# A change to a kernel

A Trainium2 kernel in raw Bass. Each change is traced through the code before it is run; then its result is given, and at the end why.

## The inputs

From the reference program:

~~~python
kernel_name = 'mk_gps_d2_gnn_r8_18c931'
~~~

The reference program's inputs, by name, type and shape:

~~~text
x: float32 [6250, 256]
src: int32 [100000]
dst: int32 [100000]
edge_weight: float32 [100000]
L0_gnn_W_l: float32 [256, 256]
L0_gnn_b_l: float32 [256]
L0_gnn_W_r: float32 [256, 256]
L0_gnn_b_r: float32 [256]
L0_gnn_att: float32 [8, 32]
L0_gnn_bias: float32 [256]
L0_mix_Wq: float32 [256, 256]
L0_mix_bq: float32 [256]
L0_mix_Wk: float32 [256, 256]
L0_mix_bk: float32 [256]
L0_mix_Wv: float32 [256, 256]
L0_mix_bv: float32 [256]
L0_mix_Wfc: float32 [256, 256]
L0_mix_bfc: float32 [256]
L0_ffn_Wg: float32 [256, 8]
L0_ffn_bg: float32 [8]
L0_ffn_W1: float32 [8, 256, 512]
L0_ffn_b1: float32 [8, 512]
L0_ffn_W2: float32 [8, 512, 256]
L0_ffn_b2: float32 [8, 256]
L1_gnn_W1: float32 [256, 64]
L1_gnn_b1: float32 [64]
L1_gnn_W2: float32 [64, 256]
L1_gnn_b2: float32 [256]
L1_mix_w_qkv: float32 [256, 768]
L1_mix_b_qkv: float32 [768]
L1_mix_kln_g: float32 [32]
L1_mix_kln_b: float32 [32]
L1_mix_vln_g: float32 [32]
L1_mix_vln_b: float32 [32]
L1_mix_w1: float32 [256, 256]
L1_mix_b1: float32 [256]
L1_mix_w2: float32 [256, 256]
L1_mix_b2: float32 [256]
L1_ffn_gate_w: float32 [256, 8]
L1_ffn_gate_b: float32 [8]
L1_ffn_w1: float32 [8, 256, 1024]
L1_ffn_b1: float32 [8, 1024]
L1_ffn_w2: float32 [8, 1024, 256]
L1_ffn_b2: float32 [8, 256]
~~~

## The kernel

This version passes the check below. Parts that the changes do not touch are left out, as marked.

~~~python
from contextlib import ExitStack
import numpy as np
import concourse.bass as bass
from concourse import mybir
ALU = mybir.AluOpType
ACT = mybir.ActivationFunctionType
AX = mybir.AxisListType
F32 = mybir.dt.float32
BF16 = mybir.dt.bfloat16
I32 = mybir.dt.int32
U32 = mybir.dt.uint32
P = 128
N = 6250
D = 256
E = 100000
H = 8
HC = D // H
KC = D // P
# ... lines 19 to 21 left out
NT = (E + P - 1) // P
EP = NT * P
GS = 8
NG = (NT + NB - 1 + GS - 1) // GS
NG += NG % 2
NS = NG * GS
# ... lines 28 to 32 left out
LW = D + H
AW = D + H + 2
CH = P // H
CS = NS // CH
CL = CS * P
MASKED = -1.0e30
EPS = 1e-5
SLOPE = 0.2
# ... lines 41 to 56 left out
    def did(self, ins):
        ins.then_inc(self.sem, 1)
        self.n += 1
# ... lines 60 to 68 left out
def pipeline(eng, count, unroll, *stages):
    stages = [(stage + (count,))[0:3] for stage in stages]
    most = max(lag for lag, _, _ in stages)
    def emit(k):
        for lag, work, n in stages:
            if 0 <= k - lag < n:
                work(k - lag, (k - lag) % unroll, (k - lag) // unroll)
    first = -(-most // unroll) + 1
    last = min(n for _, _, n in stages) // unroll
    if last - first < 2:
        first = last = 0
    for k in range(first * unroll):
        emit(k)
    if last > first:
        with eng.Fori(first, last) as i:
            for j in range(unroll):
                for lag, work, _ in stages:
                    work(i * unroll + (j - lag), (j - lag) % unroll, i + (j - lag) // unroll)
    for k in range(last * unroll, count + most):
        emit(k)
def at_least(k, n):
    return not isinstance(k, int) or k >= n
# ... lines 91 to 96 left out
def edge_steps(nc, m, a):
    with ExitStack() as ctx:
        def sb(name, shape, dt=F32):
            return ctx.enter_context(nc.sbuf_tensor("es_" + name, shape, dt))
        def ps(name):
            return ctx.enter_context(nc.psum_tensor("es_" + name, [P, 512], F32))
# ... lines 103 to 110 left out
        ones = sb("ones", [1, P])
# ... lines 112 to 145 left out
        with nc.Block() as block:
            @block.sync
            def _(sp):
# ... lines 149 to 152 left out
                sp.dma_start(m.src_p[0:E].rearrange("(a n) -> a n", a=16), a["src"].rearrange("(a n) -> a n", a=16)).then_inc(copied, 16)
# ... lines 154 to 172 left out
                sp.dma_start(m.btab, m.btab_d[0:NS].rearrange("(a n) -> a n", a=1)).then_inc(stored, 16)
                sp.dma_start(m.stab, m.stab_d[0:NS].rearrange("(a n) -> a n", a=1)).then_inc(stored, 16)
# ... lines 175 to 193 left out
            def _(pool):
                nc.gpsimd.memset(m.ident[:, :], 0.0).then_inc(identset, 1)
# ... lines 196 to 340 left out
def project_nodes(nc, m, a):
    with ExitStack() as ctx:
        def sb(name, shape, dt=F32):
            return ctx.enter_context(nc.sbuf_tensor("pn_" + name, shape, dt))
# ... lines 345 to 353 left out
        attc = sb("attc", [P, KC])
        attm = sb("attm", [P, KC, H])
        attl = sb("attl", [P, KC, H])
# ... lines 357 to 361 left out
        names = ("weights masked attset folded foldedback var std "
                 "xn_ready xn_free xt_made xt_ready xt_bank xt_used xtst0 xtst1 xl_made xr_made xl_back xr_back "
                 "xlst0 xlst1 gram_made onesset chain consts").split()
        s = {n: m.sem("pn_" + n) for n in names}
        xt_stored, xl_stored = [s["xtst0"], s["xtst1"]], [s["xlst0"], s["xlst1"]]
        with nc.Block() as block:
            @block.sync
            def _(sp):
# ... lines 370 to 372 left out
                for out, w in ((bl[:, 0:D], "L0_gnn_b_l"), (br[:, 0:D], "L0_gnn_b_r")):
                    sp.dma_start(out, a[w].partition_broadcast(P)).then_inc(s["weights"], 16)
                for out, w in ((bcol[:, 0, :], "L0_gnn_b_l"), (bcol[:, 1, :], "L0_gnn_b_r")):
                    sp.dma_start(out, a[w].rearrange("(c p) -> p c", p=P), allow_slow_non_contiguous=True).then_inc(s["weights"], 16)
                sp.dma_start(attc[:, :], a["L0_gnn_att"].rearrange("h c -> (h c)").rearrange("(c p) -> p c", p=P), allow_slow_non_contiguous=True).then_inc(s["weights"], 16)
# ... lines 378 to 390 left out
            def _(pool):
                nc.gpsimd.memset(attm[:, :, :], 1.0).then_inc(s["masked"], 1)
                pool.wait_ge(s["masked"], 1)
                nc.gpsimd.affine_select(out=attm[:, :, :], in_=attm[:, :, :], compare_op=ALU.is_ge, fill=0.0, base=0,
                                        pattern=[[P, KC], [-HC, H]], channel_multiplier=1).then_inc(s["masked"], 1)
                pool.wait_ge(s["masked"], 2)
                nc.gpsimd.affine_select(out=attm[:, :, :], in_=attm[:, :, :], compare_op=ALU.is_ge, fill=0.0, base=HC - 1,
                                        pattern=[[-P, KC], [HC, H]], channel_multiplier=-1).then_inc(s["masked"], 1)
            @block.vector
            def _(dve):
                c = Chain(dve, s["chain"])
# ... lines 402 to 410 stand in the diff
                                                      ALU.mult, ALU.add))
                c.sync()
                nc.vector.memset(m.ones[:, :], 1.0).then_inc(s["attset"], 1)
                dve.wait_ge(s["folded"], 1)
                for w, (wt, bt) in enumerate(((wl, bl), (wr, br))):
                    for q in range(KC):
                        c.did(nc.vector.tensor_copy(wt[:, q, D:LW], bank[w][:, H * q:H * q + H]))
                    c.did(nc.vector.tensor_copy(bt[:, D:LW], bank[w][:, H * KC:H * KC + H]))
                c.sync()
# ... lines 420 to 429 left out
                def evacuate(k, u, r):
# ... lines 431 to 433 left out
                    nc.vector.tensor_tensor(xls[:, u, :], xl_ps[u][:, 0:LW], bl[:, :], ALU.add).then_inc(s["xl_back"], 1)
                    dve.wait_ge(s["xr_made"], k + 1)
                    nc.vector.tensor_tensor(xr[:, bass.ds(k, 1), :].rearrange("p a d -> p (a d)"), xr_ps[u][:, 0:LW], br[:, :],
# ... lines 437 to 443 left out
            def _(act):
                finish_stats(None, act, 1, nc, m, st, None, s["var"], s["std"])
                def evacuate(k, u, r):
# ... lines 447 to 450 left out
                    nc.scalar.copy(xt[:, u, :], xt_ps[u][:, 0:D]).then_inc(s["xt_ready"], 1)
                pipeline(act, NB, 2, (0, evacuate))
            @block.tensor
            def _(pe):
                pe.wait_ge(s["attset"], 1)
                for w, wt in enumerate((wlt, wrt)):
                    for q in range(KC):
                        for h in range(KC):
                            nc.tensor.matmul(bank[w][:, H * q:H * q + H], wt[:, h, q * P:(q + 1) * P], attl[:, h, :],
                                             start=(h == 0), stop=(h == KC - 1))
                    for h in range(KC):
                        last = nc.tensor.matmul(bank[w][:, H * KC:H * KC + H], bwide[:, w, h, :], attl[:, h, :],
# ... lines 463 to 465 left out
                def turn(k, u, r):
                    pe.wait_ge(s["xn_ready"], k + 1)
                    if at_least(k, 2):
                        pe.wait_ge(s["xt_ready"], k - 1)
                    for q in range(KC):
                        last = nc.tensor.transpose(xt_ps[u][:, q * P:(q + 1) * P], xn[:, u, q * P:(q + 1) * P], m.ident[:, :])
                    last.then_inc(s["xt_made"], 1)
                def project(k, u, r):
                    pe.wait_ge(s["xt_ready"], k + 1)
                    for out, w, made, back in ((xl_ps[u], wl, "xl_made", "xl_back"), (xr_ps[u], wr, "xr_made", "xr_back")):
                        if at_least(k, 2):
                            pe.wait_ge(s[back], k - 1)
                        for q in range(KC):
                            last = nc.tensor.matmul(out[:, 0:LW], xt[:, u, q * P:(q + 1) * P], w[:, q, :],
# ... lines 480 to 486 left out
                                                start=first, stop=final)
                    last.then_inc(s["gram_made"], 1)
                pe.wait_ge(s["onesset"], 1)
                pipeline(pe, NB, 2, (0, turn), (0, gram), (1, project))
def score_edges(nc, m, a):
    with ExitStack() as ctx:
        def sb(name, shape, dt=F32):
            return ctx.enter_context(nc.sbuf_tensor("se_" + name, shape, dt))
        def ps(name, shape, dt=F32):
# ... lines 496 to 532 stand in the diff
                for c in range(CH):
                    sp.dma_start(key[c * H:(c + 1) * H, :], kd[c].partition_broadcast(H)).then_inc(s["keys"], 16)
                def store(h, u, r):
                    sp.wait_ge(landed[u], 16 * HS * (r + 1))
                    sp.dma_start(m.xj_d[bass.ds(h, 1)].rearrange("a p n -> (a p) n"),
                                 half_of(u).rearrange("p k d -> p (k d)")).then_inc(stored[u], 16)
                pipeline(sp, 2 * NG, 4, (0, store))
                sp.wait_ge(s["keys"], 16 * CH)
                for u in range(4):
# ... lines 542 to 557 stand in the diff
                        dve.wait_ge(landed[v // 2], 16 * HS * (r + 1))
                    if v % GP == 0:
# ... lines 560 to 581 stand in the diff
                    u, g, half = v // GP, 2 * r + v // GP, (v % GP) // 2
# ... lines 583 to 595 stand in the diff
                    if v % 2:
# ... lines 597 to 606 stand in the diff
                    g = 2 * r + v // GP
                    pe.wait_ge(s["oht_ready"], 2 * g + (v % GP) // 2 + 1)
                    if at_least(q, 2):
                        pe.wait_ge(s["z_ready"], q - 1)
                    blocks = blocks_of(nc, m, mybir.EngineType.PE, q * 2, 2)
                    for i in range(2):
# ... lines 613 to 640 stand in the diff
            return ctx.enter_context(nc.sbuf_tensor("ne_" + name, shape, dt))
        small, lnw, empty = sb("small", [P, NS]), sb("lnw", [P, NS]), sb("empty", [P, NS])
        cols = sb("cols", [P, 4])
        cki, carry = sb("cki", [P, 1]), sb("carry", [P, 2])
        rows = sb("rows", [1, 6, P])
        bank = [ctx.enter_context(nc.psum_tensor(f"ne_bank{i}", [P, 512], F32)) for i in range(4)]
        s = {n: m.sem("ne_" + n) for n in "w ln logw turned back cols rowps rows colps exps exped unturned done chain".split()}
        key, run = m.big1[:, 0:CL], m.big1[:, CL:2 * CL + 1]
        al, top = m.big0[:, 0:CL], m.big0[:, CL:2 * CL]
        exv = m.ex[:, :].rearrange("p (c j h) -> p c j h", c=CH, h=H)
        NQ4 = CS // 4
        assert CS % 4 == 0
        with nc.Block() as block:
            @block.vector
            def _(dve):
                c = Chain(dve, s["chain"])
                V = nc.vector
                w = m.w[:, 0:NS]
# ... lines 659 to 667 left out
                c.did(V.memset(run[:, CL:CL + 1], 0.0))
                c.did(V.tensor_tensor(run[:, 1:CL], key[:, 1:CL], key[:, 0:CL - 1], ALU.is_equal))
                c.sync()
                c.did(V.tensor_scalar(run[:, 1:CL], run[:, 1:CL], -1.0, -MASKED, ALU.add, ALU.mult))
# ... lines 672 to 676 left out
                V.tensor_tensor(top.rearrange("p (j c h) -> p c j h", c=CH, h=H), exv,
                                lnw[:, :].rearrange("p (c j) -> p c j", c=CH).unsqueeze(3).to_broadcast([P, CH, CS, H]),
# ... lines 679 to 694 left out
                for turn, (out, forward) in enumerate(((top, True), (key, False))):
                    scan(out, forward, MASKED)
                    V.tensor_copy(cols[:, 0:1], out[:, CL - 1:CL] if forward else out[:, 0:1]).then_inc(s["cols"], 1)
                    dve.wait_ge(s["rowps"], turn + 1)
# ... lines 699 to 721 left out
                    dve.wait_ge(s["colps"], turn + 1)
# ... lines 723 to 741 left out
            def _(pe):
# ... lines 743 to 749 left out
                for turn in range(2):
                    pe.wait_ge(s["cols"], turn + 1)
# ... lines 752 to 754 left out
                    pe.wait_ge(s["rows"], turn + 1)
                    nc.tensor.matmul(bank[1][:, 0:1], rows[:, 2, :], m.ones[0:1, 0:1], start=True, stop=True).then_inc(s["colps"], 1)
                for q in range(NQ4):
                    if q >= 4:
                        pe.wait_ge(s["done"], q - 3)
                    pe.wait_ge(s["exped"], min(4, (512 * (q + 1) * 4 - 1) // CL + 1))
# ... lines 761 to 764 left out
def aggregate_edges(nc, m, a):
    with ExitStack() as ctx:
        def sb(name, shape, dt=F32):
            return ctx.enter_context(nc.sbuf_tensor("ae_" + name, shape, dt))
        v = sb("v", [P, 4, GS, AW])
        oh = sb("oh", [P, 2, GS, P])
# ... lines 771 to 774 left out
        s = {n: m.sem("ae_" + n) for n in "in0 in1 in2 in3 oh_apart oh_ready low_ready high_ready ex_ready summed added zeroed".split()}
        landed = [s[f"in{u}"] for u in range(4)]
        LOW = 1
# ... lines 778 to 783 left out
        with nc.Block() as block:
            @block.sync
            def _(sp):
                sp.wait_ge(s["zeroed"], 1)
                def load(g, w, r):
                    if at_least(g, 4):
                        sp.wait_ge(s["summed"], GS * (g - 3))
                    for i in range(2):
                        sp.dma_start(v[:, w, i * GS // 2:(i + 1) * GS // 2, 0:LW],
                                     m.xj_d[bass.ds(2 * g + i, 1)].rearrange("a p (k d) -> (a p) k d", d=LW)).then_inc(landed[w], 16)
                pipeline(sp, NG, U, (0, load))
            @block.scalar
            def _(act):
                def weights(g, w, r):
                    act.wait_ge(landed[w], 32 * (r + 1))
                    nc.scalar.copy(v[:, w, :, D:LW], exps(g, 0, GS)).then_inc(s["ex_ready"], 1)
                def one_hot(g, w, r):
                    if at_least(g, 2):
                        act.wait_ge(s["summed"], GS * (g - 1))
                    for k in range(GS):
                        nc.scalar.activation(oh[:, w % 2, k, :], m.iota[:, :], ACT.Abs, bias=m.dl[:, bass.ds(g * GS + k, 1)],
                                             scale=-1.0).then_inc(s["oh_apart"], 1)
                    act.wait_ge(s["oh_apart"], GS * (g + 1))
                    nc.scalar.activation(oh[:, w % 2, :, :], oh[:, w % 2, :, :], ACT.Relu, bias=m.ones[:, 0:1], scale=-1.0)\
                        .then_inc(s["oh_ready"], 1)
                pipeline(act, NG, U, (0, one_hot), (0, weights))
            @block.gpsimd
            def _(pool):
                def scale_high(g, w, r):
                    pool.wait_ge(landed[w], 32 * (r + 1))
                    x, ex = scaled(w, g, LOW, GS)
                    nc.gpsimd.tensor_tensor(x, x, ex, ALU.mult).then_inc(s["high_ready"], 1)
                pipeline(pool, NG, U, (0, scale_high))
            @block.vector
            def _(dve):
                V = nc.vector
                V.memset(v[:, :, :, LW:AW], 1.0).then_inc(s["zeroed"], 1)
                def prepare(g, w, r):
                    dve.wait_ge(landed[w], 32 * (r + 1))
                    x, ex = scaled(w, g, 0, LOW)
                    V.tensor_tensor(x, x, ex, ALU.mult).then_inc(s["low_ready"], 1)
# ... lines 825 to 838 left out
                dve.wait_ge(s["added"], NS)
                V.tensor_tensor(acc[:, :, :], acc[:, :, :], acc1[:, :, :], ALU.add)
            @block.tensor
            def _(pe):
                def total(g, w, r):
                    pe.wait_ge(s["oh_ready"], g + 1)
                    pe.wait_ge(s["ex_ready"], g + 1)
                    pe.wait_ge(s["low_ready"], g + 1)
                    for k in range(GS):
                        if k == LOW:
                            pe.wait_ge(s["high_ready"], g + 1)
                        if at_least(g, 1):
                            pe.wait_ge(s["added"], GS * (g - 1) + k + 1)
                        nc.tensor.matmul(bank[k][:, 0:AW], oh[:, w % 2, k, :], v[:, w, k, :], start=True, stop=True)\
                            .then_inc(s["summed"], 1)
# ... lines 854 to 866 left out
def load_expert_weights0(act, m, a, loaded):
# ... lines 868 to 873 left out
    act.dma_start(m.b1_0.rearrange("p e f -> p (e f)"), a["L0_ffn_b1"].rearrange("e f -> (e f)").partition_broadcast(P)).then_inc(loaded, 16)
# ... lines 875 to 877 left out
def finish_attention(nc, m, a):
    with ExitStack() as ctx:
        def sb(name, shape, dt=F32):
            return ctx.enter_context(nc.sbuf_tensor("fa_" + name, shape, dt))
# ... lines 882 to 886 left out
        bias, bfc = sb("bias", [P, D]), sb("bfc", [P, D])
# ... lines 888 to 896 left out
        with nc.Block() as block:
            @block.sync
            def _(sp):
# ... lines 900 to 904 left out
                sp.dma_start(bias[:, :], a["L0_gnn_bias"].partition_broadcast(P)).then_inc(s["weights"], 16)
                sp.dma_start(bfc[:, :], a["L0_mix_bfc"].partition_broadcast(P)).then_inc(s["weights"], 16)
# ... lines 907 to 917 left out
            def _(pool):
# ... lines 919 to 928 left out
                def add_bias(k, u, r):
# ... lines 930 to 932 left out
                    nc.gpsimd.tensor_tensor(xb[:, u % 2, :], xs[:, u, :], bias[:, :], ALU.add).then_inc(s["xb_ready"], 1)
                pipeline(pool, NB, 4, (0, add_bias))
            @block.vector
            def _(dve):
                c = Chain(dve, s["chain"])
                V = nc.vector
                V.tensor_scalar(m.tmp0[:, :], m.acc[:, :, LW], 1.0, None, ALU.add).then_inc(s["sqrt_in"], 1)
# ... lines 940 to 970 left out
                V.tensor_tensor(bias[:, :], bias[:, :], bank[4][:, 0:D], ALU.add).then_inc(s["m0_back"], 1)
# ... lines 972 to 1050 left out
def route(nc, m, a, layer):
    with ExitStack() as ctx:
        def sb(name, shape, dt=F32):
            return ctx.enter_context(nc.sbuf_tensor(f"r{layer}_" + name, shape, dt))
# ... lines 1055 to 1077 left out
        with nc.Block() as block:
            @block.sync
            def _(sp):
                w, b = (("L0_ffn_Wg", "L0_ffn_bg"), ("L1_ffn_gate_w", "L1_ffn_gate_b"))[layer]
                sp.dma_start(wg[:, :, :], a[w].rearrange("(c p) n -> p c n", p=P)).then_inc(s["weights"], 16)
                sp.dma_start(bg[:, :], a[b].partition_broadcast(P)).then_inc(s["weights"], 16)
# ... lines 1084 to 1090 left out
            def _(pool):
# ... lines 1092 to 1106 left out
                def dispatch(g, u, r):
                    if at_least(g, 2):
                        pool.wait_ge(sent[u], 16 * 7 * pairs * r)
                    for e in range(pairs):
                        nc.gpsimd.tensor_copy(didx[:, u, e, :], m.slots[:, e, bass.ds(g * 7, 7)]).then_inc(s["indexed"], 1)
                    pool.wait_ge(s["d_ready"], 7 * g + 7)
                    pool.sem_inc(s["issued"], 1)
                    if layer == 1:
                        pool.wait_ge(s["r_ready"], 7 * g + 7)
                        pool.sem_inc(s["issued"], 1)
                        pool.wait_ge(s["t_ready"], 2 * (g + 1))
                        pool.sem_inc(s["issued"], 1)
                    pool.wait_ge(s["indexed"], pairs * (g + 1))
                    pool.sem_inc(s["issued"], 1)
# ... lines 1121 to 1238 left out
            def _(act):
# ... lines 1240 to 1246 left out
                def evacuate(k, u, r):
# ... lines 1248 to 1250 left out
                    nc.scalar.copy(xt[:, u, :], bank[u][:, 0:D]).then_inc(s["xt_ready"], 1)
# ... lines 1252 to 1262 left out
            def _(pe):
                def turn(k, u, r):
                    pe.wait_ge(s["xn_ready"], k + 1)
                    if at_least(k, 4):
                        pe.wait_ge(s["xt_ready"], k - 3)
                    for q in range(KC):
                        last = nc.tensor.transpose(bank[u][:, q * P:(q + 1) * P], xn[:, u, q * P:(q + 1) * P], m.ident[:, :])
                    last.then_inc(s["xt_made"], 1)
# ... lines 1271 to 1285 left out
def experts0(nc, m, a):
    with ExitStack() as ctx:
        def sb(name, shape, dt=F32):
            return ctx.enter_context(nc.sbuf_tensor("e0_" + name, shape, dt))
# ... lines 1290 to 1300 left out
        with nc.Block() as block:
# ... lines 1302 to 1363 left out
            def _(pe):
                def turn(j, u, r):
                    pe.wait_ge(x_in[u], 16 * (r + 1))
                    if at_least(j, 2):
                        pe.wait_ge(s["xt_ready"], j - 1)
                    for c in range(KC):
                        last = nc.tensor.transpose(xt_ps[u][:, c * P:(c + 1) * P], xs[:, u, c * P:(c + 1) * P], m.ident[:, :])
                    last.then_inc(s["xt_made"], 1)
# ... lines 1372 to 1403 left out
def combine_and_project(nc, m, a):
    with ExitStack() as ctx:
        def sb(name, shape, dt=F32):
            return ctx.enter_context(nc.sbuf_tensor("cp_" + name, shape, dt))
        G = 7
        NGR = NB // G
        idx = sb("idx", [P, 2, 2, G], U32)
# ... lines 1411 to 1419 left out
        with nc.Block() as block:
            @block.gpsimd
            def _(pool):
                def gather(g, u, r):
                    if at_least(g, 2):
                        pool.wait_ge(y_in[u], 16 * G * 2 * r)
                        pool.wait_ge(s["used"], g - 1)
                    for e in range(2):
                        nc.gpsimd.tensor_copy(idx[:, u, e, :], m.back[:, e, bass.ds(g * G, G)]).then_inc(s["indexed"], 1)
                    pool.wait_ge(s["indexed"], 2 * (g + 1))
                    pool.sem_inc(s["issued"], 1)
                    for i in range(G):
                        for e in range(2):
                            nc.gpsimd.indirect_dma_start(y[:, u, e, i, :], None, m.y0_d,
                                                         bass.IndirectOffsetOnAxis(ap=idx[:, u, e, i:i + 1], axis=0))\
                                .then_inc(y_in[u], 16)
# ... lines 1436 to 1449 left out
            def _(dve):
# ... lines 1451 to 1486 left out
                def scale(g, u, r):
# ... lines 1488 to 1494 left out
            def _(act):
                def finish(g, u, r):
                    act.wait_ge(s["var"], g + 1)
                    nc.scalar.activation(group(m.tmp1, g), group(m.tmp0, g), ACT.Sqrt).then_inc(s["std"], 1)
                    for i in range(G):
# ... lines 1500 to 1505 left out
                        nc.scalar.copy(xt[:, i, :], bank[i % 4][:, 0:D]).then_inc(s["xt_ready"], 1)
                pipeline(act, NGR, 2, (0, finish))
            @block.tensor
            def _(pe):
                def turn(g, i):
                    k = g * G + i
                    pe.wait_ge(s["xn_ready"], k + 1)
                    if at_least(g, 1) or i >= 3:
                        pe.wait_ge(s["xt_ready"], k - 2)
                    for q in range(KC):
                        last = nc.tensor.transpose(bank[i % 4][:, q * P:(q + 1) * P], xn[:, i, q * P:(q + 1) * P], m.ident[:, :])
                    last.then_inc(s["xt_made"], 1)
# ... lines 1518 to 1536 left out
def convolve(nc, m, a, which):
    with ExitStack() as ctx:
        def sb(name, shape, dt=F32):
            return ctx.enter_context(nc.sbuf_tensor(f"v{which}_" + name, shape, dt))
        NR = NG // 2
        rows = m.big0[:, 2 * NB * MH:2 * NB * MH + RING * MH].rearrange("p (r n) -> p r n", n=MH)
        oh = sb("oh", [P, 2, GS, P])
        xt = sb("xt", [P, D])
        bank = [ctx.enter_context(nc.psum_tensor(f"v{which}_bank{i}", [P, 512], F32)) for i in range(8)]
        s = {n: m.sem(f"v{which}_" + n) for n in "in0 in1 tiles_in oh_ready summed added started xt_in weights".split()}
        landed = [s["in0"], s["in1"]]
        iota = bank[3 + which][:, 0:P]
# ... lines 1549 to 1571 left out
        with nc.Block() as block:
            @block.gpsimd
            def _(pool):
                for g in range(TG):
                    if g >= 2:
                        pool.wait_ge(landed[g % 2], 16 * GS * (g // 2))
                        pool.sem_inc(s["tiles_in"], 1)
                    if g + NB // GS + 2 > RING // GS:
                        pool.wait_ge(s["summed"], g + NB // GS + 2 - RING // GS)
                    for t in range(g * GS, min((g + 1) * GS, NT)):
                        nc.gpsimd.indirect_dma_start(rows[:, t % RING, :], None, table,
                                                     bass.IndirectOffsetOnAxis(ap=m.srct[:, t:t + 1], axis=0)).then_inc(landed[g % 2], 16)
                for g in (TG - 2, TG - 1):
                    pool.wait_ge(landed[g % 2], 16 * (GS * (g // 2) + min(GS, NT - g * GS)))
                    pool.sem_inc(s["tiles_in"], 1)
            @block.sync
            def _(sp):
                if which == 0:
                    w = a["L1_mix_w_qkv"].rearrange("(c p) (h t d) -> c t p h d", p=P, h=H, t=3)
                    b = a["L1_mix_b_qkv"].rearrange("(h t d) -> t h d", h=H, t=3)
                    for t in range(2):
                        for c in range(KC):
                            sp.dma_start(wkv[:, c, t, :, :], w[c, 1 + t]).then_inc(s["weights"], 16)
                        sp.dma_start(bkv[:, t, :, :], b[1 + t].partition_broadcast(P)).then_inc(s["weights"], 16)
                    sp.dma_start(b1row[:, :], a["L1_gnn_b1"].partition_broadcast(P)).then_inc(s["weights"], 16)
                else:
# ... lines 1598 to 1612 left out
                    sp.dma_start(b2[:, :], a["L1_mix_b2"].partition_broadcast(P)).then_inc(s["weights"], 16)
# ... lines 1614 to 1624 left out
            def _(dve):
                V = nc.vector
                V.tensor_copy(iota, m.iota[:, :]).then_inc(s["started"], 1)
# ... lines 1628 to 1640 left out
                def one_hot(g, u):
                    if at_least(g, 2):
                        dve.wait_ge(s["summed"], g - 1)
                    V.tensor_tensor(oh[:, u, :, :], iota.unsqueeze(1).to_broadcast([P, GS, P]),
                                    m.dl[:, bass.ds(g * GS, GS)].unsqueeze(2).to_broadcast([P, GS, P]),
                                    ALU.is_equal).then_inc(s["oh_ready"], 1)
# ... lines 1647 to 1655 left out
                def variance(k, u, r):
                    dve.wait_ge(s["squared"], k + 1)
                    V.tensor_reduce(var[:, :, :], sq[:, :, :, :], AX.X, ALU.add).then_inc(s["summed16"], 1)
# ... lines 1659 to 1662 left out
                def scale(k, u, r):
# ... lines 1664 to 1669 left out
                    wide = rstd[:, :, :].unsqueeze(3).to_broadcast([P, 2, H, HC])
# ... lines 1671 to 1696 left out
                def refresh():
                    dve.wait_ge(s["added"], NS)
# ... lines 1699 to 1712 left out
                def fold():
                    c = Chain(dve, s["chain"])
                    wide = lambda row: row[:, :].unsqueeze(1).to_broadcast([P, P // HC, HC])
# ... lines 1716 to 1745 left out
            def _(act):
# ... lines 1747 to 1763 left out
                if which == 0:
                    pipeline(act, NB, 1, (1, root), (0, square))
                    act.wait_ge(s["kv_used"], NB)
                    for q in range(KC):
                        nc.scalar.copy(m.gram[:, q, 0:P + 1], bank[4 + q][:, 0:P + 1]).then_inc(s["sums_out"], 1)
                        nc.scalar.copy(m.gram[:, q, P + 1:2 * P + 1], bank[6 + q][:, 0:P]).then_inc(s["sums_out"], 1)
# ... lines 1770 to 1774 left out
            def _(pe):
                def total(g, u):
                    pe.wait_ge(s["oh_ready"], g + 1)
                    if at_least(g, 2):
                        pe.wait_ge(s["added"], GS * (g - 1))
                    tiles = tiles_needed(nc, m, mybir.EngineType.PE, g)
                    at = slots_of(nc, m, mybir.EngineType.PE, g * GS, GS)
                    pe.wait_ge(s["tiles_in"], tiles)
                    for k in range(GS):
                        last = nc.tensor.matmul(bank[u][:, k * MH:(k + 1) * MH], oh[:, u, k, :], of_block(rows, at[k]),
                                                start=True, stop=True)
                    last.then_inc(s["summed"], 1)
# ... lines 1787 to 1842 left out
def finish_convolution(nc, m, a):
    with ExitStack() as ctx:
        def sb(name, shape, dt=F32):
            return ctx.enter_context(nc.sbuf_tensor("fc_" + name, shape, dt))
        w2, ut, us = sb("w2", [MH + 1, D]), sb("ut", [MH + 1, 4, P]), sb("us", [P, 4, MH])
        bank = [ctx.enter_context(nc.psum_tensor(f"fc_bank{i}", [P, 512], F32)) for i in range(6)]
        s = {n: m.sem("fc_" + n) for n in "weights ones u_ready ut_made ut_ready made res_ready stat".split()}
        with nc.Block() as block:
# ... lines 1851 to 1855 left out
            def _(dve):
                V = nc.vector
                V.memset(ut[MH:MH + 1, :, :], 1.0).then_inc(s["ones"], 1)
                def scale(k, u, r):
# ... lines 1860 to 1871 left out
            def _(act):
                def evacuate(k, u, r):
# ... lines 1874 to 1876 left out
                    nc.scalar.copy(ut[0:MH, u, :], bank[u][0:MH, 0:P]).then_inc(s["ut_ready"], 1)
                pipeline(act, NB, 4, (0, evacuate))
            @block.tensor
            def _(pe):
                def turn(k, u, r):
                    if at_least(k, 4):
                        pe.wait_ge(s["ut_ready"], k - 3)
                    pe.wait_ge(s["u_ready"], k + 1)
                    nc.tensor.matmul(bank[u][0:MH, 0:P], us[:, u, :], m.ident[:, :], start=True, stop=True).then_inc(s["ut_made"], 1)
# ... lines 1886 to 1891 left out
                pe.wait_ge(s["ones"], 1)
# ... lines 1893 to 1901 left out
def experts1(nc, m, a):
    with ExitStack() as ctx:
        def sb(name, shape, dt=F32):
            return ctx.enter_context(nc.sbuf_tensor("e1_" + name, shape, dt))
        FC, UT = F1 // P, CT // 2
# ... lines 1907 to 1915 left out
        idx = sb("idx", [P, 2, UT], U32)
# ... lines 1917 to 1923 left out
        with nc.Block() as block:
# ... lines 1925 to 1940 left out
            def _(pool):
                def scatter(j, v, r):
                    u = v % 2
                    pool.wait_ge(s["indexed"], j + 1)
                    pool.sem_inc(s["issued"], 1)
                    pool.wait_ge(s["finished"], j + 1)
                    pool.sem_inc(s["issued"], 1)
# ... lines 1948 to 1954 left out
            def _(dve):
# ... lines 1956 to 1966 left out
                def finish(j, v, r):
# ... lines 1968 to 1973 left out
                    V.tensor_copy(idx[:, u, :], xs[v][:, :, RW - 1]).then_inc(s["indexed"], 1)
# ... lines 1975 to 1982 left out
                    for i in range(3):
                        c.sync()
                        dve.sem_inc(s["issued"], 1)
# ... lines 1986 to 1996 left out
            def _(act):
                def relu(j, v, r):
# ... lines 1999 to 2001 left out
                    for f in range(FC):
                        act.wait_ge(s["h_made"], FC * j + f + 1)
                        nc.scalar.activation(ht[:, f, 0:used[v % 2]], h_ps[f % 2][:, 0:used[v % 2]], ACT.Relu,
                                             bias=b1e[:, v // 2, f:f + 1]).then_inc(s["h_ready"], 1)
                pipeline(act, NU, 4, (0, relu))
            @block.tensor
            def _(pe):
                def turn(j, v, r):
                    pe.wait_ge(x_in[v], 16 * (r + 1))
                    if at_least(j, 1):
                        pe.wait_ge(s["xt_ready"], KC * j)
                    for q in range(KC):
                        for t in range(UT):
                            last = nc.tensor.transpose(xt_ps[q][:, t * P:(t + 1) * P], xs[v][:, t, q * P:(q + 1) * P], m.ident[:, :])
                    last.then_inc(s["xt_made"], 1)
# ... lines 2017 to 2028 left out
                def down(j, v, r):
# ... lines 2030 to 2038 left out
                    nc.tensor.transpose(xt_ps[0][0:1, 0:P], m.ident[:, 0:1], m.ident[:, :]).then_inc(s["down"], 1)
                pipeline(pe, NU, 4, (1, up), (0, turn), (1, down))
def memory(nc, ctx):
    m = Chip()
    def sb(name, shape, dt=F32):
        return ctx.enter_context(nc.sbuf_tensor(name, shape, dt))
# ... lines 2045 to 2053 left out
    m.xnt_d, m.xl_d = dram("xnt_d", [NB, P, D]), dram("xl_d", [NB, P, LW])
    m.ident, m.iota, m.ones = sb("ident", [P, P]), sb("iota", [P, P]), sb("ones", [P, P])
    tabs = sb("tabs", [3, NS], I32)
    m.btab, m.stab, m.need = tabs[0:1, :], tabs[1:2, :], tabs[2:3, 0:NG]
    m.need_d = dram("need_d", [SPAD], I32)
    m.src, m.dl = sb("src_steps", [P, NS], U32), sb("dl_steps", [P, NS])
    m.w = sb("w_steps", [P, NS])
    m.srct = sb("src_tiles", [P, NT], U32)
    m.stab_d = dram("stab_d", [SPAD], I32)
    m.buf0_d, m.y0_d = dram("buf0_d", [T0 * P, D]), dram("y0_d", [T0 * P, D])
    m.buf1_d = dram("buf1_d", [NE * CT * P, RW])
    m.dinv, m.prob, m.st, m.e8 = sb("dinv", [P, NB]), sb("prob", [P, NB]), sb("st", [P, NB, 6]), sb("e8", [P, NE])
    m.slots, m.back, m.etab = sb("slots", [P, 2, NB], U32), sb("back", [P, 2, NB], U32), sb("etab", [1, T0], I32)
    m.xj_d = dram("xj_d", [2 * NG, P, GS // 2 * LW])
# ... lines 2068 to 2074 stand in the diff
    m.notfirst = gram[:, 0:NE * NB].rearrange("p (e b) -> p e b", e=NE)
    m.t_d = dram("t_d", [NB, P, MH])
    m.m2, m.c2 = sb("m2", [P, KC, D]), sb("c2", [P, KC])
    m.big0, m.big1 = sb("big0", [P, 2 * CL]), sb("big1", [P, 2 * CL + 8])
    m.table = m.big0[:, 0:NB * MH].rearrange("p (b n) -> p b n", n=MH)
    m.agg = m.big0[:, NB * MH:2 * NB * MH].rearrange("p (b n) -> p b n", n=MH)
    return m
def build(nc, a, out):
    with ExitStack() as ctx:
# ... lines 2084 to 2098 left out
        for which in range(2):
# ... lines 2100 to 2124 left out
~~~

## The check

Each version is built for the chip and then run in the instruction-level simulator with its race detector on. The run must end, and the outputs must be finite and agree with the reference within bounds. A version can fail by a data race, a semaphore race, a deadlock, NaN or inf, wrong values, a read of memory that it has not written, or a refusal by the build. The simulator fills memory that was never written with NaN and refuses most reads of bytes that still belong to an earlier tile.

## Change 1, to the kernel above

~~~diff
--- before.py
+++ after.py
@@ -402,9 +402,7 @@
                 dve.wait_ge(s["weights"], 16 * 9)
                 dve.wait_ge(s["masked"], 3)
                 for q in range(KC):
-                    c.did(nc.vector.tensor_scalar(m.atta[:, q, :], attm[:, q, :], attc[:, q:q + 1], (1 - SLOPE) / 2,
-                                                  ALU.mult, ALU.mult))
-                    c.did(nc.vector.tensor_scalar(attl[:, q, :], attm[:, q, :], attc[:, q:q + 1], (1 + SLOPE) / 2,
+                    c.did(nc.vector.tensor_scalar(attl[:, q, :], attm[:, q, :], attc[:, q:q + 1], SLOPE,
                                                   ALU.mult, ALU.mult))
                     for w in range(2):
                         c.did(nc.vector.tensor_scalar(bwide[:, w, q, :], m.iota[:, :], 0.0, bcol[:, w, q:q + 1],
@@ -496,37 +494,33 @@
             return ctx.enter_context(nc.psum_tensor("se_" + name, shape, dt))
         GP = GS // 2
         HS = GS // 2
-        idx = sb("idx", [P, 4, HS], U32)
-        xj = sb("xj", [P, 2, GS, LW])
+        xj = m.big1[:, CL:CL + 2 * GS * LW].rearrange("p (u k d) -> p u k d", u=2, k=GS)
         half_of = lambda u: xj[:, u // 2, (u % 2) * HS:(u % 2 + 1) * HS, :]
         oh, identb = sb("oh", [P, 2, GS, P], BF16), sb("identb", [P, P], BF16)
         oht = sb("oht", [P, 2, GS, P])
         z = sb("z", [P, 2, GS, LW])
-        zt = sb("zt", [P, 2, 512])
-        oht_ps = ps("oht_ps", [P, 4 * P], BF16)
+        w = sb("w", [P, 2, 2, D])
+        attb = sb("attb", [P, D])
+        oht_ps = [ps(f"oht_ps{i}", [P, 8 * P], BF16) for i in range(2)]
         z_ps = [ps(f"z_ps{i}", [P, 2, 512]) for i in range(2)]
-        zt_ps = [ps(f"zt_ps{i}", [P, 512]) for i in range(2)]
-        al_ps = ps("al_ps", [P, 512])
         s = {n: m.sem("se_" + n) for n in
-             "indexed issued xj0 xj1 xj2 xj3 st0 st1 st2 st3 oh_ready oht_made oht_ready z_made z_ready zt_made zt_ready att_made al_ready keys".split()}
+             "xj0 xj1 xj2 xj3 st0 st1 st2 st3 att_in att_scaled oh_apart oh_ready oht_made oht_ready z_made z_ready weighed totalled al_ready keys".split()}
         landed, stored = [s[f"xj{u}"] for u in range(4)], [s[f"st{u}"] for u in range(4)]
         key = m.big1[:, 0:CL]
         table = m.xl_d.rearrange("b p d -> (b p) d")
         with nc.Block() as block:
             @block.gpsimd
             def _(pool):
-                def gather(h, u, r):
-                    if at_least(h, 4):
+                for h in range(2 * NG):
+                    u, r = h % 4, h // 4
+                    if h >= 4:
                         pool.wait_ge(landed[u], 16 * HS * r)
                         pool.wait_ge(s["z_ready"], 2 * h - 6)
                         pool.wait_ge(stored[u], 16 * r)
-                    nc.gpsimd.tensor_copy(idx[:, u, :], m.src[:, bass.ds(h * HS, HS)]).then_inc(s["indexed"], 1)
-                    pool.wait_ge(s["indexed"], h + 1)
-                    pool.sem_inc(s["issued"], 1)
                     for k in range(HS):
+                        t = h * HS + k
                         nc.gpsimd.indirect_dma_start(half_of(u)[:, k, :], None, table,
-                                                     bass.IndirectOffsetOnAxis(ap=idx[:, u, k:k + 1], axis=0)).then_inc(landed[u], 16)
-                pipeline(pool, 2 * NG, 4, (0, gather))
+                                                     bass.IndirectOffsetOnAxis(ap=m.src[:, t:t + 1], axis=0)).then_inc(landed[u], 16)
             @block.sync
             def _(sp):
                 kd = m.key_d[0:NS, :].rearrange("(c j) e -> c (j e)", c=CH)
@@ -542,16 +536,11 @@
                     sp.wait_ge(stored[u], 16 * (2 * NG // 4))
             @block.vector
             def _(dve):
-                nc.vector.tensor_copy(identb[:, :], m.ident[:, :])
-                def one_hot(q, v, r):
-                    if v % GP:
-                        return
-                    u, g = v // GP, 2 * r + v // GP
-                    if at_least(q, 2 * GP):
-                        dve.wait_ge(s["oht_made"], 2 * (g - 1))
-                    nc.vector.tensor_tensor(oh[:, u, :, :], m.iota[:, :].unsqueeze(1).to_broadcast([P, GS, P]),
-                                            m.dl[:, bass.ds(g * GS, GS)].unsqueeze(2).to_broadcast([P, GS, P]),
-                                            ALU.is_equal).then_inc(s["oh_ready"], 1)
+                nc.vector.tensor_copy(identb[:, :], m.ident[:, :]).then_inc(s["att_scaled"], 1)
+                dve.wait_ge(s["att_in"], 16)
+                nc.vector.tensor_scalar(attb[:, :], attb[:, :], 1 - SLOPE, None, ALU.mult).then_inc(s["att_scaled"], 1)
+                dve.wait_ge(s["att_scaled"], 2)
+                wide = attb[:, :].unsqueeze(1).to_broadcast([P, 2, D])
                 def add(q, v, r):
                     u, k = v // GP, 2 * (v % GP)
                     if v % 2 == 0:
@@ -560,22 +549,43 @@
                         if at_least(q, 2 * GP):
                             dve.wait_ge(s["al_ready"], 2 * r + v // GP - 1)
                     dve.wait_ge(s["z_made"], q + 1)
-                    if at_least(q, 2 * GP):
-                        dve.wait_ge(s["zt_made"], q - (2 * GP - 1))
                     nc.vector.tensor_tensor(z[:, u, k:k + 2, :], z_ps[v % 2][:, :, 0:LW], xj[:, u, k:k + 2, :],
                                             ALU.add).then_inc(s["z_ready"], 1)
+                def weigh(q, v, r):
+                    u, k = v // GP, 2 * (v % GP)
+                    dve.wait_ge(s["z_ready"], q + 1)
+                    if at_least(q, 2):
+                        dve.wait_ge(s["totalled"], q - 1)
+                    nc.vector.scalar_tensor_tensor(w[:, v % 2, :, :], z[:, u, k:k + 2, 0:D], 0.0, wide,
+                                                   ALU.max, ALU.mult).then_inc(s["weighed"], 1)
+                def total(q, v, r):
+                    dve.wait_ge(s["weighed"], q + 1)
+                    nc.vector.tensor_reduce(m.ex[:, bass.ds(q * 2 * H, 2 * H)],
+                                            w[:, v % 2, :, :].rearrange("p k (h c) -> p (k h) c", h=H), AX.X, ALU.add)\
+                        .then_inc(s["totalled"], 1)
                 def scores(q, v, r):
                     if v % GP != GP - 1:
                         return
                     u, g = v // GP, 2 * r + v // GP
-                    dve.wait_ge(s["att_made"], q + 1)
-                    dve.wait_ge(s["z_ready"], q + 1)
-                    nc.vector.tensor_tensor(m.ex[:, bass.ds(g * GS * H, GS * H)].rearrange("p (k h) -> p k h", h=H),
-                                            al_ps[:, 0:GS * H].rearrange("p (k h) -> p k h", h=H), z[:, u, :, D:LW],
-                                            ALU.add).then_inc(s["al_ready"], 1)
-                pipeline(dve, NS // 2, 2 * GP, (7, scores), (0, one_hot), (3, add))
+                    dve.wait_ge(s["totalled"], q + 1)
+                    ex = m.ex[:, bass.ds(g * GS * H, GS * H)].rearrange("p (k h) -> p k h", h=H)
+                    nc.vector.tensor_tensor(ex, ex, z[:, u, :, D:LW], ALU.add).then_inc(s["al_ready"], 1)
+                pipeline(dve, NS // 2, 2 * GP, (0, add), (1, weigh), (2, total), (3, scores))
             @block.scalar
             def _(act):
+                act.dma_start(attb[:, :], a["L0_gnn_att"].rearrange("h c -> (h c)").partition_broadcast(P)).then_inc(s["att_in"], 16)
+                def one_hot(q, v, r):
+                    if v % GP:
+                        return
+                    u, g = v // GP, 2 * r + v // GP
+                    if at_least(q, 2 * GP):
+                        act.wait_ge(s["oht_made"], 2 * (g - 1))
+                    for k in range(GS):
+                        nc.scalar.activation(oh[:, u, k, :], m.iota[:, :], ACT.Abs, bias=m.dl[:, bass.ds(g * GS + k, 1)],
+                                             scale=-1.0).then_inc(s["oh_apart"], 1)
+                    act.wait_ge(s["oh_apart"], GS * (g + 1))
+                    nc.scalar.activation(oh[:, u, :, :], oh[:, u, :, :], ACT.Relu, bias=m.ones[:, 0:1], scale=-1.0)\
+                        .then_inc(s["oh_ready"], 1)
                 def one_hot_turned(q, v, r):
                     if v % 2:
                         return
@@ -583,13 +593,9 @@
                     act.wait_ge(s["oht_made"], 2 * g + half + 1)
                     if at_least(q, 2 * GP):
                         act.wait_ge(s["z_made"], GP * (g - 1))
-                    nc.scalar.copy(oht[:, u, 4 * half:4 * half + 4, :].rearrange("p k n -> p (k n)"), oht_ps[:, :]).then_inc(s["oht_ready"], 1)
-                def absolute(q, v, r):
-                    act.wait_ge(s["zt_made"], q + 1)
-                    if at_least(q, 2):
-                        act.wait_ge(s["att_made"], q - 1)
-                    nc.scalar.activation(zt[:, v % 2, :], zt_ps[v % 2][:, :], ACT.Abs).then_inc(s["zt_ready"], 1)
-                pipeline(act, NS // 2, 2 * GP, (0, one_hot_turned), (5, absolute))
+                    nc.scalar.copy(oht[:, u, 4 * half:4 * half + 4, :].rearrange("p k n -> p (k n)"), oht_ps[half][:, 0:4 * P])\
+                        .then_inc(s["oht_ready"], 1)
+                pipeline(act, NS // 2, 2 * GP, (0, one_hot), (4, one_hot_turned))
             @block.tensor
             def _(pe):
                 def turn_one_hot(q, v, r):
@@ -597,10 +603,10 @@
                         return
                     u, g, half = v // GP, 2 * r + v // GP, (v % GP) // 2
                     pe.wait_ge(s["oh_ready"], g + 1)
-                    if at_least(q, 2):
-                        pe.wait_ge(s["oht_ready"], 2 * g + half)
+                    if at_least(q, 2 + 2):
+                        pe.wait_ge(s["oht_ready"], 2 * g + half - 1)
                     for k in range(4):
-                        last = nc.tensor.transpose(oht_ps[:, k * P:(k + 1) * P], oh[:, u, 4 * half + k, :], identb[:, :])
+                        last = nc.tensor.transpose(oht_ps[half][:, k * P:(k + 1) * P], oh[:, u, 4 * half + k, :], identb[:, :])
                     last.then_inc(s["oht_made"], 1)
                 def expand(q, v, r):
                     u, k = v // GP, 2 * (v % GP)
@@ -613,28 +619,7 @@
                         last = nc.tensor.matmul(z_ps[v % 2][:, i, 0:LW], oht[:, u, k + i, :], of_block(m.xr, blocks[i]),
                                                 start=True, stop=True)
                     last.then_inc(s["z_made"], 1)
-                def turn(q, v, r):
-                    u, k = v // GP, 2 * (v % GP)
-                    pe.wait_ge(s["z_ready"], q + 1)
-                    if at_least(q, 2):
-                        pe.wait_ge(s["zt_ready"], q - 1)
-                    for i in range(2):
-                        for c in range(KC):
-                            last = nc.tensor.transpose(zt_ps[v % 2][:, i * D + c * P:i * D + (c + 1) * P],
-                                                       z[:, u, k + i, c * P:(c + 1) * P], m.ident[:, :])
-                    last.then_inc(s["zt_made"], 1)
-                def attend(q, v, r):
-                    k, g = 2 * (v % GP), 2 * r + v // GP
-                    pe.wait_ge(s["zt_ready"], q + 1)
-                    if v % GP == 0 and at_least(q, GP):
-                        pe.wait_ge(s["al_ready"], g)
-                    for i in range(2):
-                        for c in range(KC):
-                            last = nc.tensor.matmul(al_ps[:, (k + i) * H:(k + i + 1) * H],
-                                                    zt[:, v % 2, i * D + c * P:i * D + (c + 1) * P], m.atta[:, c, :],
-                                                    start=(c == 0), stop=(c == KC - 1))
-                    last.then_inc(s["att_made"], 1)
-                pipeline(pe, NS // 2, 2 * GP, (0, turn_one_hot), (2, expand), (4, turn), (6, attend))
+                pipeline(pe, NS // 2, 2 * GP, (0, turn_one_hot), (2, expand))
 def normalise_edges(nc, m, a):
     with ExitStack() as ctx:
         def sb(name, shape, dt=F32):
@@ -2068,7 +2053,6 @@
     m.ex = sb("ex", [P, NS * H])
     m.mean, m.rstd = sb("mean", [P, NB]), sb("rstd", [P, NB])
     m.tmp0, m.tmp1 = sb("tmp0", [P, NB]), sb("tmp1", [P, NB])
-    m.atta = sb("atta", [P, KC, H])
     m.kvt, m.bd = sb("kvt", [P, KC, P]), sb("bd", [P, KC, P])
     gram = sb("gram", [P, KC * (D + 1)])
     m.gram = gram[:, :].rearrange("p (c n) -> p c n", c=KC)
~~~

### Trace

1. Hunks in order.
 - project_nodes: `m.atta` write removed; `attl` is scaled by `SLOPE`.
 - score_edges set-up: `xj` moves into `m.big1[:, CL:...]`; `idx`, `zt`, `zt_ps`, `al_ps` go; `w`, `attb` and two `oht_ps` banks come; the semaphore list changes.
 - Pool: gather becomes a straight Python loop indexing `m.src` directly.
 - DVE: `identb` copy now increments `att_scaled`; `attb` is scaled; `one_hot` leaves; `weigh` and `total` come; `scores` adds in `m.ex`.
 - ACT: loads `attb`, takes over `one_hot`, drops `absolute`; `one_hot_turned` reads `oht_ps[half]`.
 - PE: `turn_one_hot` uses two banks; `turn` and `attend` go.
 - memory: `m.atta` goes.

2. Arithmetic of the score. The old form was 0.6·z + 0.4·|z|, from (1+0.2)/2 and (1-0.2)/2. The new form is 0.2·z through `attl`, plus 0.8·max(z,0) through `attb` times `1 - SLOPE`. For z>0 both give z, and for z<0 both give 0.2z. The two are equal.

3. Does `xj` fit in `big1`, clear of `key`? NB = 49 and NT = 782, so (782+48+7)//8 = 104 = NG, and NS = 832. CS = 52, CL = 6656. `xj` needs 2·8·264 = 4224 columns, ending at 10880, below 2·CL+8 = 13320. `key = m.big1[:, 0:CL]` ends where `xj` begins. The definition of `m.xr` is left out. One row per partition needs 49·264 = 12936 columns if it has the shape that `xr[:, bass.ds(k, 1), :]` suggests, which cannot sit in the 6664 upper columns. `run` uses the upper part only in normalise_edges, a later function. Disjoint on the printed lines.

4. PSUM: `oht_ps` is 1024 bf16 = 2 KiB each, so two banks; each `z_ps` is 2·512 fp32 = two banks, so four. The total is six of eight. SBUF shrinks: `w` (4096 bytes) and `attb` (1024) replace `xj` (16896), `zt` (4096) and `idx` (64).

5. Gather reuse. At h=4, u=0, r=1: `landed[0]` ≥ 64, `z_ready` ≥ 2, `stored[0]` ≥ 16. Half 0 holds pairs 0 and 1, so two adds consume it. At h=100, r=25: `landed[0]` ≥ 1600, `z_ready` ≥ 194, and half 96 is pairs 192 and 193. At h=207: `z_ready` ≥ 408 covers half 203, pairs 406 and 407. Indices come from `m.src`, 832 columns, last t = 831. In bounds, and the slot is guarded against its readers.

6. DVE chain. `attb` is loaded on ACT's queue with `att_in` 16, DVE waits 16, scales it in place, then waits `att_scaled` 2 (copy plus scale). `weigh(0)` waits `z_ready` 1, `total(0)` waits `weighed` 1. `weigh(2)` rewrites `w[:, 0]` after `totalled` ≥ 1. `total(q)` writes `m.ex` columns 16q..16q+15; group g reads 64g..64g+63 after `totalled` ≥ 4g+4. At the last pair q = 415 the end is 6656 = NS·H. `add(8)` overwrites `z[:, 0]` only after `al_ready` ≥ 1, given by `scores(3)` at trip 6, before trip 8. Ordered throughout.

7. Do ACT and PE deadlock? ACT trip 8 `one_hot(8)` waits `oht_made` ≥ 2: PE turns q=0 and q=2 have no bank wait, since `at_least(q, 2 + 2)` is false. PE turn q=4 waits `oht_ready` ≥ 1, given by `one_hot_turned(0)` at ACT trip 4. PE turn q=6 waits `oht_ready` ≥ 2, from ACT trip 6. ACT trip 12 waits `oht_made` ≥ 4, from those two turns, then `z_made` ≥ 4 for turned q=8, from expands 0..3, which need only `oht_ready` ≤ 2 and `z_ready` ≤ 2. The cycle stays open.

8. One-hot on ACT: Abs of dl - iota, then Relu(1 - x). Distance 0 gives 1, and integer distances of 1 or more give 0. bf16 rounding cannot turn a distance of at least 1 into one below 1. Eight `oh_apart` increments per group, wait GS·(g+1), then the Relu. Values agree with `is_equal` on integers.

9. Who orders `identb` before its reader? It is written on DVE: `nc.vector.tensor_copy(identb[:, :], m.ident[:, :]).then_inc(s["att_scaled"], 1)`. It is read on PE: `nc.tensor.transpose(oht_ps[half]..., oh[...], identb[:, :])`. Formerly the PE's `oh_ready` increment came from a DVE instruction queued behind the copy. Now `oh_ready` comes from ACT's Relu.

10. Could ACT pass the order along? For q=0 `one_hot` has no wait but `oh_apart` 8, ACT's own count; the `oht_made` wait starts at q=8. ACT's earlier `dma_start` waits for nothing. So no DVE event precedes the first `oh_ready`.

11. Could PE wait elsewhere? The first PE trip is `turn_one_hot(0)`: its only wait is `oh_ready` ≥ 1, with the `oht_ready` wait off until q=4. `att_scaled` is waited on only by DVE, at 2. PE's first wait on a DVE count is `z_ready` in `expand(2)`, at trip 4, after turns q=0 and q=2 are queued. Both accesses are in the same block, so no block boundary lies between them. The write and the read are unordered. The Trainium skill states that engines run in parallel and synchronize only through semaphores, and that unsynced access to the same memory is a real hazard.

12. Likely timing: the copy is DVE's first instruction, while ACT must do eight Abs and a Relu first, so the data would probably be there in time. That makes NaN or an unwritten read unlikely, but leaves the accesses without an order for the detector.

13. Remaining places. The wait on `oht_ready` ≥ 2g+half-1 frees the right bank: half-turn n needs copy n-2 done, a count of n-1. `m.atta` has no printed reader left; unseen lines are not judged.

14. Weighing: arithmetic, space, slots and progress hold. The one fault is the missing edge from the DVE copy of `identb` to the PE transposes, present on every schedule from the first transpose. The forecast is a data race on `identb`.

Verdict before the run: it fails with a data race (chance of passing: 4 in 100).

### Result

The version failed with a data race.

~~~text
RaceCondition: Single-core race (core 0)
READ(se_identb) without proper synchronization with prior op WRITE(se_identb) which is DVE instruction #304, but this READ is only synchronized with DVE instructions through #303.
Prior Instruction I-4021 : DVE TensorCopy out=[dt.bfloat16@se_identb_set:[[128, 128], [1, 128]]] in=[dt.float32@ident_set:[[128, 128], [1, 128]]]  update:S[se_att_scaled]++1
Current Instruction I-4581 :  PE Matmult wait:S[se_oh_ready]>=1 out=[dt.bfloat16@se_oht_ps0_set:[[1024, 128], [1, 128]]] in=[dt.bfloat16@se_identb_set:[[128, 128], [1, 128]], dt.bfloat16@se_oh_set:[[2048, 128], [1, 128]]] start_tensor_calc=True stop_tensor_calc=True is_transpose=True tile_size=(128, 128) tile_position=(0, 0) 
~~~

## Trying a fix

Steps 9 to 11 found it: DVE instruction #304 is the `identb` copy that increments `se_att_scaled`, and PE's I-4581 reads `se_identb` waiting only for `se_oh_ready` ≥ 1, now ACT's. PE must wait on `att_scaled` before its pipeline; the count 2 covers both DVE increments.

~~~diff
--- before.py
+++ after.py
@@ -620,4 +620,5 @@
                                                 start=True, stop=True)
                     last.then_inc(s["z_made"], 1)
+                pe.wait_ge(s["att_scaled"], 2)
                 pipeline(pe, NS // 2, 2 * GP, (0, turn_one_hot), (2, expand))
 def normalise_edges(nc, m, a):
~~~

Every transpose follows the wait, so it follows the copy into `identb`. Both increments of `att_scaled` are counted, and none remains to race. No cycle arises: the scaling of `attb` waits only for `att_in`, whose DMA is ACT's first instruction and waits for nothing. No space or other count changes. The slot waits on `w`, `oht_ps`, `oht` and `xj` hold when recounted; what remains is a fault in left-out lines that the early stop hid. Chance of passing: 90 in 100.

The patched version passed the check.

The run confirms that the wait closes the race on `identb` and that no other fault shows in the simulator. The patch cures the fault with more order than needed: the count 2 also holds PE's first transpose behind the load and scaling of `attb`, which that transpose does not read. Count 1 would do, since the copy is queued first on DVE and the scaling's increment, which that wait would not count, is ordered after the copy's; no run with count 1 is shown. ACT's one-hot stays.

## Why change 1 failed

By the Trainium skill's architecture page, engines run in parallel and synchronize only through semaphores. Before the change, `oh_ready` came from DVE's `is_equal` instruction, queued behind the copy, so one wait covered both `oh` and `identb`. The same page calls unsynced access to the same memory a real hazard, so a chip is exposed too; actual corruption there is a matter of timing, and no chip run is shown.

The trace in hindsight. Steps 9 to 11 decided it and hold: the writer of `identb` stayed on DVE while the producer of `oh_ready` moved to ACT. The forecast named the buffer that the race detector reported.

Step 7 leaves out one wait on PE at ACT trip 12: `one_hot_turned(8)` also waits `oht_made` ≥ 5, from PE turn q=8, which needs `oh_ready` ≥ 3 and `oht_ready` ≥ 3, both given at ACT trip 8, so its conclusion stands.

Step 3 rested on left-out lines for `m.xr`, step 8 assumed integer `dl`, and step 12's timing was a guess. The patched version adds only one wait and passes, which settles for the simulator the doubts over `xj`, deadlock and arithmetic.

To carry over. When a producer moves to another engine, list every other access, read or write, that its semaphore covered through the old engine's queue order, such as the write of a constant at the start. For each, find an order, by a wait, an explicit drain or a block's boundary, that still puts it before the accesses that conflict with it.
